# A change to a kernel

A Trainium2 kernel in raw Bass. Each change is traced through the code before it is run; then its result is given, and at the end why.

## The inputs

From the reference program:

~~~python
kernel_name = 'mk_recurrent_d1_jaxref_r4_177763'
_drawn_inputs = setup_inputs
def setup_inputs(seed: int=0):
    np.random.seed(seed)
    _w = jnp.asarray
    def _L0_attn_setup():
        import jax, jax.numpy as jnp
        import numpy as np
        D_INNER = 512
        D_STATE = 16
        DT_RANK = 128
        BATCH = 2
        SEQLEN = 512
        key = jax.random.key(seed)
        ks = jax.random.split(key, 5)
        x = jax.random.normal(ks[0], (BATCH, SEQLEN, D_INNER), dtype=jnp.float32)
        x_proj_w = jax.random.normal(ks[1], (DT_RANK + 2 * D_STATE, D_INNER), dtype=jnp.float32) * (1.0 / np.sqrt(D_INNER))
        dt_proj_w = jax.random.normal(ks[2], (D_INNER, DT_RANK), dtype=jnp.float32) * (1.0 / np.sqrt(DT_RANK))
        dt_proj_b = jax.random.normal(ks[3], (D_INNER,), dtype=jnp.float32) * 0.1
        a_init = jnp.broadcast_to(jnp.arange(1, D_STATE + 1, dtype=jnp.float32)[None, :], (D_INNER, D_STATE))
        A_log = jnp.log(a_init)
        D_param = jnp.ones((D_INNER,), dtype=jnp.float32)
        return {'x': x, 'x_proj_w': x_proj_w, 'dt_proj_w': dt_proj_w, 'dt_proj_b': dt_proj_b, 'A_log': A_log, 'D_param': D_param}
    _L0_attn_in = _L0_attn_setup()
    def _L0_ffn_setup():
        import jax, jax.numpy as jnp
        import numpy as np
        N, S, D = (8, 512, 512)
        O = 512
        E = 8
        K = 2
        key = jax.random.key(seed)
        ks = jax.random.split(key, 5)
        scale_in = 1.0 / np.sqrt(D)
        x = jax.random.normal(ks[0], (N, S, D), dtype=jnp.float32)
        gate_w = jax.random.uniform(ks[1], (D, E), dtype=jnp.float32, minval=-scale_in, maxval=scale_in)
        gate_b = jax.random.uniform(ks[2], (E,), dtype=jnp.float32, minval=-scale_in, maxval=scale_in)
        expert_w = jax.random.uniform(ks[3], (E, D, O), dtype=jnp.float32, minval=-scale_in, maxval=scale_in)
        expert_b = jax.random.uniform(ks[4], (E, O), dtype=jnp.float32, minval=-scale_in, maxval=scale_in)
        return {'x': x, 'gate_w': gate_w, 'gate_b': gate_b, 'expert_w': expert_w, 'expert_b': expert_b}
    _L0_ffn_in = _L0_ffn_setup()
    _d = {'L0_attn_x': _L0_attn_in['x'], 'L0_attn_x_proj_w': _L0_attn_in['x_proj_w'], 'L0_attn_dt_proj_w': _L0_attn_in['dt_proj_w'], 'L0_attn_dt_proj_b': _L0_attn_in['dt_proj_b'], 'L0_attn_A_log': _L0_attn_in['A_log'], 'L0_attn_D_param': _L0_attn_in['D_param'], 'L0_ffn_gate_w': _L0_ffn_in['gate_w'], 'L0_ffn_gate_b': _L0_ffn_in['gate_b'], 'L0_ffn_expert_w': _L0_ffn_in['expert_w'], 'L0_ffn_expert_b': _L0_ffn_in['expert_b']}
    _x0 = _d['L0_attn_x']
    _d['L0_attn_x'] = jax.random.normal(jax.random.fold_in(jax.random.key(seed), 1), (16, 512, 512), dtype=_x0.dtype)
    del _x0
    return _d
def setup_inputs(seed=0):
    import zlib
    import numpy as np
    out = dict(_drawn_inputs(seed))
    spreads = {'L0_attn_D_param': (1.0, 0.2)}
    factors = {}
    for name, (base, spread) in spreads.items():
        noise = np.random.default_rng([zlib.crc32(name.encode()), seed]).standard_normal(out[name].shape)
        drawn = base * np.exp(spread * noise) if base else spread * noise
        out[name] = jnp.asarray(drawn.astype(out[name].dtype))
    for name, factor in factors.items():
        out[name] = (out[name] * factor).astype(out[name].dtype)
    return out
~~~

## The kernel

This version passes the check below. Parts that the changes do not touch are left out, as marked.

~~~python
from contextlib import ExitStack
import concourse.bass as bass
from concourse import mybir
ALU = mybir.AluOpType
ACT = mybir.ActivationFunctionType
F32 = mybir.dt.float32
F32R = mybir.dt.float32r
U32 = mybir.dt.uint32
P = 128
LN_EPS = 1e-5
DA_BANKS = 3
P_SLOTS = 4
QUAD = 4
STEPS = {2: "Z1", 18: "Z2", 34: "Z3", 38: "NT0", 40: "NT1", 42: "NT2", 44: "NT3", 46: "NX1", 47: "NX2",
         49: "NG", 51: "NZ0"}
ACT_LAG = 7
DVE_LAG = 6
GATE_LAG = 6
LEAD_STEPS = ["NT0", "NT1", "NT2", "NT3", "NX1", "NX2", "NG", "NZ0"]
ORDER = list(STEPS.values())
def build(nc, x, xw, dw, db, alog, dpar, gw, gb, ew, eb, out):
    B, T, D = x.shape
    R = dw.shape[0]
    N = alog.shape[2]
    E = gw.shape[1]
    DT, TT = D // P, T // P
    UNITS = DT * N
    NQ = N // QUAD
    GROUPS = E * TT
    ADDS = (E - 1) * TT
    GROUP_AT = {4 + (g * 9) // 5: g for g in range(GROUPS)}
    ctx = ExitStack()
    with ctx:
        def sb(name, shape, dt=F32):
            return ctx.enter_context(nc.sbuf_tensor(name, shape, dt))
        def psum(name, shape):
            return ctx.enter_context(nc.psum_tensor(name, shape, F32))
        def sem(name):
            return ctx.enter_context(nc.semaphore(name))
        w_parts = nc.dram_tensor("w_parts", (E, P, 2 * DT * D), F32, kind="Internal").ap()
        bc_dram = nc.dram_tensor("bc_rows", (B, 2 * N * T), F32, kind="Internal").ap()
        scan_ps = psum("scan_ps", [P, DA_BANKS, T])
        y_ps = psum("y_ps", [P, 2, TT, P])
        exp_ps = psum("exp_ps", [P, 2, D])
        proj_ps = psum("proj_ps", [P, T])
        ident = sb("ident", [P, P])
        ones = sb("ones", [1, P])
        xw_sb = sb("xw_sb", [P, DT, R + 2 * N])
        dw_sb = sb("dw_sb", [P, D])
        db_sb = sb("db_sb", [P, DT])
        a_sb = sb("a_sb", [P, DT, N])
        dpar_sb = sb("dpar_sb", [P, DT])
        gw_sb = sb("gw_sb", [P, DT, E])
        gb_sb = sb("gb_sb", [1, E])
        EB_ROWS = 32 + E
        eb_raw = sb("eb_raw", [EB_ROWS, D])
        eb_sb = sb("eb_sb", [EB_ROWS, D], F32R)
        pick_f = sb("pick_f", [EB_ROWS, E])
        pick = sb("pick", [EB_ROWS, E], F32R)
# ... lines 60 to 67 left out
        xT = sb("xT", [P, DT, T])
# ... lines 69 to 74 left out
        delta = sb("delta", [P, 2, T])
        u_sb = sb("u_sb", [P, 2, T])
        pad = sb("pad", [P, 1])
        sp_a = sb("sp_a", [P, T])
        sp_r = sb("sp_r", [P, T])
        xD = sb("xD", [P, 2, T])
        dbx = sb("dbx", [P, 2, QUAD, T])
        p_sb = sb("p_sb", [P, P_SLOTS, T])
        logit = sb("logit", [P, TT, E])
# ... lines 84 to 91 left out
        s_sb = sb("s_sb", [P, TT, D])
# ... lines 93 to 101 left out
        const_p = sem("const_p")
# ... lines 103 to 108 left out
        proj_done = sem("proj_done")
        proj_used = sem("proj_used")
        sp_step = sem("sp_step")
        sp_ready = sem("sp_ready")
        xd_ready = sem("xd_ready")
        delta_ready = sem("delta_ready")
        u_ready = sem("u_ready")
        gate_step = sem("gate_step")
        half_ready = sem("half_ready")
        da_ready = sem("da_ready")
        dbx_ready = sem("dbx_ready")
        scanned = sem("scanned")
        p_ready = sem("p_ready")
        p_used = sem("p_used")
# ... lines 123 to 125 left out
        eb_step = sem("eb_step")
# ... lines 127 to 138 left out
        def from_start(count):
            return max(count, 0) if isinstance(count, int) else count
        def is_last(b):
            return isinstance(b, int) and b == B - 1
        def is_first(b):
            return isinstance(b, int) and b == 0
        def step_no(b, name):
            if b is None:
                return LEAD_STEPS.index(name)
            order = [s for s in ORDER if s[0] != "N"] if is_last(b) else ORDER
            return b * len(ORDER) + (len(LEAD_STEPS) + order.index(name))
        def t_copied(b, dt):
            if isinstance(b, int) and b == 0:
                return step_no(None, f"NT{dt}") + 1
            return step_no(b - 1, f"NT{dt}") + 1
        print("LEFT", nc.sbuf_bytes_remaining)
        block = ctx.enter_context(nc.Block())
        def over_batches(eng, body):
            body(0, 0)
            body(1, 1)
            with eng.Fori(1, B // 2 - 1) as i:
                body(i * 2, 0)
                body(i * 2 + 1, 1)
            body(B - 2, 0)
            body(B - 1, 1)
        @block.sync
        def _(sp):
            def load_x(b):
                sp.dma_start(xn[:], x[bass.ds(b, 1)].rearrange("a (t p) d -> p (a t) d", p=P)).then_inc(x_in, 16)
            def send_bc(b, no):
                sp.wait_ge(proj_used, no + 1)
                sp.dma_start(bc_dram[bass.ds(b, 1), :].rearrange("a (r t) -> (a r) t", t=T),
                             bc_row[:]).then_inc(bc_out, 16)
# ... lines 172 to 183 left out
            def keep_parts(e):
                sp.wait_ge(wl_done, (e + 1) * DT)
                sp.dma_start(w_parts[e], w_sb[:, e % 2].rearrange("p h c o -> p (h c o)").bitcast(F32)).then_inc(w_kept[e % 2], 16)
            load_x(0)
            for dst, src in ((xw_sb[:], xw.rearrange("(c k) r -> k c r", k=P)), (dw_sb[:], dw),
                             (db_sb[:], db), (a_sb[:], alog), (dpar_sb[:], dpar),
                             (gw_sb[:], gw.rearrange("(c k) e -> k c e", k=P)), (gb_sb[:], gb),
                             (eb_raw[0:E, :], eb), (eb_raw[32:32 + E, :], eb)):
                sp.dma_start(dst, src).then_inc(w_const, 16)
            sp.wait_ge(proj_done, step_no(None, "NT3") + 1)
            load_x(1)
            send_bc(0, step_no(None, "NX2"))
            sp.wait_ge(bc_out, 16)
            for q in range(NQ):
                load_bc(0, q, "b")
# ... lines 199 to 207 left out
            def batch(b, par):
                if is_first(b):
                    for e in range(E):
                        load_raw(e)
                        keep_parts(e)
                    more_input(b)
                else:
                    for tt in range(2):
                        load_xo(b - 1, tt)
                    for e in range(2, E):
                        sp.wait_ge(e_done, b * GROUPS + (e - 1) * TT)
                        load_w(e)
                        if e == 3:
                            for tt in range(2):
                                store(b - 1, tt)
                                load_xo(b - 1, tt + 2)
                        if e == 4:
                            for tt in range(2, TT):
                                store(b - 1, tt)
                        if e == 6 and not is_last(b):
                            more_input(b)
                if not is_last(b):
                    sp.wait_ge(bc_out, (b + 2) * 16)
                    for q in range(NQ):
                        sp.wait_ge(dbx_ready, b * DT * NQ + (DT - 1) * NQ + q + 1)
                        load_bc(b + 1, q, "b")
                        sp.wait_ge(p_ready, b * UNITS + (DT - 1) * N + (q + 1) * QUAD)
                        load_bc(b + 1, q, "c")
                    for e in range(2):
                        sp.wait_ge(e_done, (b + 1) * GROUPS - (1 - e) * TT)
                        if is_first(b):
                            sp.wait_ge(w_kept[e], E // 2 * 16)
                        load_w(e)
            def more_input(b):
                if not (isinstance(b, int) and b == B - 2):
                    sp.wait_ge(proj_done, step_no(b, "NT3") + 1)
                    load_x(b + 2)
                send_bc(b + 1, step_no(b, "NX2"))
            over_batches(sp, batch)
            for tt in range(2):
                load_xo(B - 1, tt)
# ... lines 249 to 254 left out
                sp.wait_ge(out_st[tt], B * 2 * 16)
        @block.gpsimd
        def _(pool):
            nc.gpsimd.memset(ones[:], 1.0).then_inc(const_p, 1)
            nc.gpsimd.memset(ident[:], 0.0).then_inc(const_p, 1)
            nc.gpsimd.memset(pick_f[:], 0.0).then_inc(const_p, 1)
            for e in range(E):
                nc.gpsimd.memset(iota[:, e:e + 1], float(e)).then_inc(const_p, 1)
            pool.wait_ge(const_p, 3 + E)
            nc.gpsimd.affine_select(out=ident[:], in_=ident[:], compare_op=ALU.not_equal, fill=1.0,
                                    base=0, pattern=[[-1, P]], channel_multiplier=1).then_inc(const_p, 1)
            for half_no in range(2):
                pool.wait_ge(const_p, 4 + E + half_no)
                nc.gpsimd.affine_select(out=pick_f[:], in_=pick_f[:], compare_op=ALU.not_equal, fill=1.0,
                                        base=-32 * half_no, pattern=[[-1, E]],
                                        channel_multiplier=1).then_inc(const_p, 1)
            def dbx_quad(b, j):
                dt, q = j // NQ, j % NQ
# ... lines 273 to 280 left out
            def gate_value(b, tt):
                if tt % 2 == 0:
                    pool.wait_ge(sig_ready, b * 2 + tt // 2 + 1)
                nc.gpsimd.tensor_tensor(acc[:, tt], acc[:, tt], sig[:, tt % 2], ALU.mult).then_inc(g_ready, 1)
            def add_x(b, tt):
                pool.wait_ge(sg_done, b * TT + tt + 1)
                pool.wait_ge(xo_in[tt % 2], (b * 2 + tt // 2 + 1) * 16)
                nc.gpsimd.tensor_tensor(xo[:, tt % 2], xo[:, tt % 2], s_sb[:, tt], ALU.add).then_inc(out_sum, 1)
            def batch(b, par):
                for j in range(DT * NQ):
                    dbx_quad(b, j)
                    if not is_first(b):
                        if j in (2, 3):
                            gate_value(b - 1, 2 * (j - 2))
                            gate_value(b - 1, 2 * (j - 2) + 1)
                        if j in (4, 5, 6, 7):
                            add_x(b - 1, j - 4)
            over_batches(pool, batch)
            for tt in range(TT):
                gate_value(B - 1, tt)
# ... lines 301 to 303 left out
        def _(act):
# ... lines 305 to 309 left out
            def copy_t(b, dt, no):
                act.wait_ge(proj_done, no + 1)
                if dt == 0:
                    act.wait_ge(u_ready, b * DT)
                    act.wait_ge(xd_ready, b * DT)
                    act.wait_ge(xl_ready, b * DT)
                nc.scalar.activation(xT[:, dt, :], proj_ps[:], ACT.Copy).then_inc(proj_used, 1)
            def split_x(b, dt):
                act.wait_ge(proj_used, t_copied(b, dt))
                act.wait_ge(e_done, b * GROUPS)
                act.wait_ge(xl_ready, from_start((b - 1) * DT + dt + 1))
                nc.scalar.activation(xh[:, dt, :], xT[:, dt, :], ACT.Copy).then_inc(xh_ready, 1)
            def copy_dun(no):
                act.wait_ge(proj_done, no + 1)
                nc.scalar.activation(dun[:], proj_ps[:], ACT.Copy).then_inc(proj_used, 1)
            def copy_bc(b, no):
                act.wait_ge(proj_done, no + 1)
                act.wait_ge(bc_out, b * 16)
                nc.scalar.activation(bc_row[:], proj_ps[0:2 * N, :], ACT.Copy).then_inc(proj_used, 1)
            def softplus(b, dt, no):
                k = b * DT + dt
                act.wait_ge(proj_done, no + 1)
                act.wait_ge(delta_ready, k)
                bias = db_sb[:, dt:dt + 1]
                nc.scalar.activation(sp_a[:], proj_ps[:], ACT.Abs, bias=bias).then_inc(sp_step, 1)
                nc.scalar.activation(sp_r[:], proj_ps[:], ACT.Relu, bias=bias).then_inc(proj_used, 1)
                act.wait_ge(sp_step, k * 2 + 1)
                nc.scalar.activation(sp_a[:], sp_a[:], ACT.Exp, scale=-1.0).then_inc(sp_step, 1)
                act.wait_ge(proj_used, t_copied(b, dt))
                act.wait_ge(p_used, from_start((k - 2) * N + 1))
                nc.scalar.activation(xD[:, dt % 2, :], xT[:, dt, :], ACT.Copy,
                                     scale=dpar_sb[:, dt:dt + 1]).then_inc(xd_ready, 1)
                act.wait_ge(sp_step, k * 2 + 2)
                nc.scalar.activation(sp_a[:], sp_a[:], ACT.Ln, bias=1.0).then_inc(sp_ready, 1)
            def da_unit(b, par, j):
                dt, n = j // N, j % N
                u = b * UNITS + j
                if n == 0:
                    act.wait_ge(delta_ready, b * DT + dt + 1)
                back = DA_BANKS if j >= DA_BANKS else (1 if j == 0 else DA_BANKS + 1)
                act.wait_ge(p_ready, from_start(u - back + 1))
                nc.scalar.activation(scan_ps[:, j % DA_BANKS, :], delta[:, dt % 2, :], ACT.Exp,
                                     scale=a_sb[:, dt, n:n + 1]).then_inc(da_ready, 1)
            def copy_y(b, dt):
                k = b * DT + dt
                act.wait_ge(p_used, (k + 1) * N)
                act.wait_ge(out_sum, b * TT)
                nc.scalar.activation(s_sb[:, :, dt * P:(dt + 1) * P], y_ps[:, dt % 2], ACT.Copy).then_inc(y_used, 1)
            def expert_relu(b, par, g):
                e, tt = g // TT, g % TT
                G = b * GROUPS + g
# ... lines 361 to 373 left out
            def sigmoid(b, pair, part):
                c = (b * 2 + pair) * 2
                src = acc[:, 2 * pair:2 * pair + 2]
                if part == 0:
                    act.wait_ge(e_added, (b + 1) * ADDS)
                    act.wait_ge(g_ready, b * TT + 2 * pair)
                    nc.scalar.activation(sig[:], src, ACT.Exp, scale=-1.0).then_inc(sig_step, 1)
                if part == 1:
                    act.wait_ge(sig_step, c + 1)
                    nc.scalar.activation(sig[:], sig[:], ACT.Ln, bias=1.0).then_inc(sig_step, 1)
                if part == 2:
                    act.wait_ge(sig_step, c + 2)
                    nc.scalar.activation(sig[:], sig[:], ACT.Exp, scale=-1.0).then_inc(sig_ready, 1)
# ... lines 387 to 390 left out
            act.wait_ge(w_const, 9 * 16)
            nc.scalar.activation(a_sb[:], a_sb[:], ACT.Exp).then_inc(a_exp, 1)
            for dt in range(DT):
                copy_t(0, dt, step_no(None, f"NT{dt}"))
            copy_dun(step_no(None, "NX1"))
            copy_bc(0, step_no(None, "NX2"))
            softplus(0, 0, step_no(None, "NZ0"))
            act.wait_ge(a_ready, 1)
            def batch(b, par):
                nxt = not is_last(b)
                for j in range(UNITS):
                    if j == 20 and nxt:
                        ln_root(b + 1)
                    name = STEPS.get(j - ACT_LAG + 1)
                    if name and (nxt or name[0] != "N"):
                        no = step_no(b, name)
                        if name[:2] == "NT":
                            copy_t(b + 1, int(name[2]), no)
                        elif name == "NX1":
                            copy_dun(no)
                        elif name == "NX2":
                            copy_bc(b + 1, no)
                        elif name == "NZ0":
                            softplus(b + 1, 0, no)
                        elif name[0] == "Z":
                            softplus(b, int(name[1]), no)
                    if j - ACT_LAG in GROUP_AT:
                        expert_relu(b, par, GROUP_AT[j - ACT_LAG])
                    if j - ACT_LAG + UNITS in GROUP_AT and not is_first(b):
                        expert_relu(b - 1, 1 - par, GROUP_AT[j - ACT_LAG + UNITS])
                    if j == 2:
                        for dt in range(DT):
                            split_x(b, dt)
                    if j == 7 and not is_first(b):
                        copy_y(b - 1, DT - 1)
                    if j % N == 12 and j >= N:
                        copy_y(b, j // N - 1)
                    if not is_first(b) and 7 <= j < 13:
                        sigmoid(b - 1, (j - 7) // 3, (j - 7) % 3)
                    da_unit(b, par, j)
            over_batches(act, batch)
            for j in range(ACT_LAG):
# ... lines 433 to 439 left out
        def _(dve):
            def ln_stats(b, tt):
                dve.wait_ge(x_in, (b + 1) * 16)
                nc.vector.bn_stats(stats[:, tt, :], xn[:, tt, :]).then_inc(bn_done if tt == TT - 1 else bn_part, 1)
# ... lines 444 to 470 left out
            def delta_u(b, dt):
                k = b * DT + dt
                dve.wait_ge(sp_ready, k + 1)
                dve.wait_ge(proj_used, t_copied(b, dt))
                dve.wait_ge(da_ready, from_start((k - 1) * N))
                nc.vector.tensor_tensor(delta[:, dt % 2, :], sp_a[:], sp_r[:], ALU.add).then_inc(delta_ready, 1)
                dve.wait_ge(delta_ready, k + 1)
                dve.wait_ge(dbx_ready, from_start((k - 1) * NQ))
                nc.vector.tensor_tensor(u_sb[:, dt % 2, :], delta[:, dt % 2, :], xT[:, dt, :],
                                        ALU.mult).then_inc(u_ready, 1)
# ... lines 481 to 491 left out
                dve.wait_ge(wh_done, e * DT + c + 1)
                nc.vector.tensor_tensor(w_sb[:, e % 2, 1, c, :], xo[:, c % 2], high.bitcast(F32),
                                        ALU.subtract).then_inc(wl_done, 1)
            GATE_CHAIN = 4
            def gate(b, par, no):
                dve.wait_ge(proj_done, no + 1)
                nc.vector.tensor_copy(logit[:], proj_ps[:, 0:TT * E].rearrange("p (t e) -> p t e", e=E)
                                      ).then_inc(proj_used, 1)
                dve.wait_ge(proj_used, no + 1)
                nc.vector.memset(pad[:], 0.0)
                c = b * GATE_CHAIN
                for tt in range(TT):
                    last = nc.vector.max(top[:, tt, :], logit[:, tt, :])
                last.then_inc(gate_step, 1)
                dve.wait_ge(gate_step, c + 1)
                nc.vector.memset(pad[:], 0.0)
                for tt in range(TT):
                    last = nc.vector.max_index(topi[:, tt, :], top[:, tt, :], logit[:, tt, :])
                last.then_inc(gate_step, 1)
                dve.wait_ge(gate_step, c + 2)
                nc.vector.tensor_copy(topf[:], topi[:]).then_inc(gate_step, 1)
                dve.wait_ge(gate_step, c + 3)
                for tt in range(TT):
                    for s in range(2):
                        last = nc.vector.tensor_scalar(hot[:, s, tt, :], iota[:], topf[:, tt, s:s + 1], 0.5,
                                                       ALU.is_equal, ALU.mult)
                last.then_inc(gate_step, 1)
                dve.wait_ge(gate_step, c + 4)
                dve.wait_ge(e_used, from_start((b - 1) * GROUPS))
                nc.vector.tensor_tensor(half[:, par], hot[:, 0], hot[:, 1], ALU.add).then_inc(half_ready, 1)
            def scan(b, j):
                u = b * UNITS + j
# ... lines 524 to 529 left out
            def times_c(b, j):
                dt, n = j // N, j % N
                u = b * UNITS + j
                dve.wait_ge(scanned, u + 1)
                if dt == 0 and n % QUAD == 0:
                    dve.wait_ge(c_in[n // QUAD], (b + 1) * 16)
                dve.wait_ge(p_used, from_start(u - P_SLOTS + 1))
                nc.vector.tensor_tensor(p_sb[:, j % P_SLOTS, :], scan_ps[:, j % DA_BANKS, :], c_sb[:, n, :],
                                        ALU.mult).then_inc(p_ready, 1)
            def expert_add(b, g):
                tt = g % TT
# ... lines 541 to 544 left out
            def times_g(b, tt):
                dve.wait_ge(y_used, (b + 1) * DT)
                dve.wait_ge(g_ready, b * TT + tt + 1)
                nc.vector.tensor_tensor(s_sb[:, tt], s_sb[:, tt], acc[:, tt], ALU.mult).then_inc(sg_done, 1)
            TIMES_G_AT = (10, 11, 12, 14)
            for tt in range(TT):
                ln_stats(0, tt)
            ln_var(0)
            ln_newton(0)
            for tt in range(TT):
                ln_apply(0, tt)
            dve.wait_ge(a_exp, 1)
            nc.vector.tensor_scalar(a_sb[:], a_sb[:], -1.0, None, ALU.mult).then_inc(a_ready, 1)
            dve.wait_ge(const_p, 6 + E)
            nc.vector.tensor_copy(pick[:], pick_f[:]).then_inc(eb_step, 1)
            nc.vector.memset(eb_sb[:].bitcast(F32), 0.0).then_inc(eb_step, 1)
            dve.wait_ge(eb_step, 2)
            dve.wait_ge(w_const, 9 * 16)
            for lo in (0, 32):
                nc.vector.tensor_copy(eb_sb[lo:lo + E, :], eb_raw[lo:lo + E, :]).then_inc(eb_step, 1)
            dve.wait_ge(eb_step, 4)
            nc.vector.tensor_tensor(eb_sb[32:32 + E, :], eb_raw[32:32 + E, :], eb_sb[32:32 + E, :].bitcast(F32),
                                    ALU.subtract).then_inc(eb_step, 1)
            gate(0, 0, step_no(None, "NG"))
            delta_u(0, 0)
            def batch(b, par):
                nxt = not is_last(b)
                for j in range(UNITS):
# ... lines 573 to 590 left out
                        if j >= 10 and (j - 3) % 7 < DT and (j - 3) // 7 < E:
                            split_w((j - 3) // 7, (j - 3) % 7)
                    name = STEPS.get(j - GATE_LAG)
                    if name == "NG" and nxt:
                        gate(b + 1, 1 - par, step_no(b, name))
                    name = STEPS.get(j - DVE_LAG)
                    if name and name[0] == "Z":
# ... lines 598 to 616 left out
        def _(pe):
            def bank_free(no):
                pe.wait_ge(proj_used, no)
            def turn_x(b, dt, no):
# ... lines 621 to 624 left out
                for tt in range(TT):
                    last = nc.tensor.matmul(proj_ps[:, tt * P:(tt + 1) * P], xn[:, tt, dt * P:(dt + 1) * P],
                                            ident[:], start=True, stop=True, is_transpose=True)
                last.then_inc(proj_done, 1)
            def x_proj(lo, hi, no):
                bank_free(no)
                for c in range(DT):
                    last = nc.tensor.matmul(proj_ps[0:hi - lo, :], xw_sb[:, c, lo:hi], xT[:, c, :],
                                            start=(c == 0), stop=(c == DT - 1))
                last.then_inc(proj_done, 1)
            def dt_proj(dt, no):
                bank_free(no)
                nc.tensor.matmul(proj_ps[:], dw_sb[:, dt * P:(dt + 1) * P], dun[:],
                                 start=True, stop=True).then_inc(proj_done, 1)
            def gate(no):
                bank_free(no)
                for tt in range(TT):
                    dst = proj_ps[:, tt * E:(tt + 1) * E]
                    for c in range(DT):
                        nc.tensor.matmul(dst, xT[:, c, tt * P:(tt + 1) * P], gw_sb[:, c, :],
                                         start=(c == 0), stop=False)
                    last = nc.tensor.matmul(dst, ones[:], gb_sb[:], start=False, stop=True)
                last.then_inc(proj_done, 1)
            def expert(b, g):
                e, tt = g // TT, g % TT
                if g == 0:
                    pe.wait_ge(xl_ready, (b + 1) * DT)
                if tt == 0 and is_first(b):
                    pe.wait_ge(wl_done, (e + 1) * DT)
# ... lines 654 to 665 left out
            def add_y(b, j):
                dt, n = j // N, j % N
                k = b * DT + dt
                y = y_ps[:, dt % 2]
                if n == 0:
                    pe.wait_ge(y_used, from_start(k - 1))
                    pe.wait_ge(xd_ready, k + 1)
                    for tt in range(TT):
                        nc.tensor.matmul(y[:, tt, :], xD[:, dt % 2, tt * P:(tt + 1) * P], ident[:],
                                         start=(tt == 0), stop=False, is_transpose=True, skip_group_check=True)
                pe.wait_ge(p_ready, b * UNITS + j + 1)
                for tt in range(TT):
                    last = nc.tensor.matmul(y[:, tt, :], p_sb[:, j % P_SLOTS, tt * P:(tt + 1) * P], ident[:],
                                            start=False, stop=(n == N - 1), is_transpose=True,
                                            skip_group_check=True)
                last.then_inc(p_used, 1)
            def steps_for(name, b, no):
                if name[:2] == "NT":
                    turn_x(b, int(name[2]), no)
                elif name == "NX1":
                    x_proj(0, R, no)
                elif name == "NX2":
                    x_proj(R, R + 2 * N, no)
                elif name == "NG":
                    gate(no)
                elif name == "NZ0":
                    dt_proj(0, no)
            pe.wait_ge(const_p, 6 + E)
            pe.wait_ge(eb_step, 5)
            for name in LEAD_STEPS:
                if name == "NX1":
                    pe.wait_ge(w_const, 9 * 16)
                steps_for(name, 0, step_no(None, name))
            def batch(b, par):
                for j in range(UNITS):
                    name = STEPS.get(j)
                    if name and name[0] == "N":
                        if not is_last(b):
                            steps_for(name, b + 1, step_no(b, name))
                    elif name:
                        dt_proj(int(name[1]), step_no(b, name))
                    if j in GROUP_AT:
                        expert(b, GROUP_AT[j])
                    add_y(b, j)
            over_batches(pe, batch)
_SHAPES = {"out": (16, 512, 512)}
def kernel(L0_attn_x, L0_attn_x_proj_w, L0_attn_dt_proj_w, L0_attn_dt_proj_b, L0_attn_A_log, L0_attn_D_param,
# ... lines 713 to 717 left out
    def lay(a):
        return np.ascontiguousarray(a)
# ... lines 720 to 735 left out
    args = [nc.dram_tensor(f"in_{n}", a.shape, mb.dt.from_np(a.dtype), kind="ExternalInput").ap()
            for n, a in arrays.items()]
    out = nc.dram_tensor("out", _SHAPES["out"], mb.dt.float32, kind="ExternalOutput").ap()
# ... lines 739 to 742 left out
~~~

## The check

Each version is built for the chip and then run in the instruction-level simulator with its race detector on. The run must end, and the outputs must be finite and agree with the reference within bounds. A version can fail by a data race, a semaphore race, a deadlock, NaN or inf, wrong values, a read of memory that it has not written, or a refusal by the build. The simulator fills memory that was never written with NaN and refuses most reads of bytes that still belong to an earlier tile. The race detector takes semaphore waits and drains, with what follows from them, as order. Queue order serves between TensorE's matmuls and transposes, except in the row-tile case below; on another engine it does not order a compute instruction's write after an earlier compute instruction's read, whatever the distance. It also counts as data races, when nothing orders them, two engines on one PSUM bank and 32-partition quadrant, reads included; two matmuls from different row tiles of one tiling mode into one bank and quadrant; and two Pool instructions in which different Q7 cores both read or both write the same 16 partitions, the cores being counted from each operand's start partition. A wait on an engine's compute instruction covers its earlier compute instructions. Most reads of SBUF or PSUM bytes last written under another tensor's name are refused, padding included.

## Change 1, to the kernel above

~~~diff
--- before.py
+++ after.py
@@ -9,14 +9,20 @@
 P = 128
 LN_EPS = 1e-5
 DA_BANKS = 3
-P_SLOTS = 4
+P_SLOTS = 6
 QUAD = 4
-STEPS = {2: "Z1", 18: "Z2", 34: "Z3", 38: "NT0", 40: "NT1", 42: "NT2", 44: "NT3", 46: "NX1", 47: "NX2",
-         49: "NG", 51: "NZ0"}
+STEPS = {2: "Z1", 18: "Z2", 34: "Z3", 38: "NT0", 40: "NT1", 42: "NT2", 44: "NT3", 45: "NX0", 47: "NX1",
+         49: "NR", 50: "NS", 52: "NZ0"}
 ACT_LAG = 7
 DVE_LAG = 6
+XD_AT = 4
 GATE_LAG = 6
-LEAD_STEPS = ["NT0", "NT1", "NT2", "NT3", "NX1", "NX2", "NG", "NZ0"]
+EXPERTS_FROM = 4
+Y_AT = 7
+SIG_AT = 7
+G_AT = 2
+TIMES_G_AT = (10, 11, 12, 14)
+LEAD_STEPS = ["NT0", "NT1", "NT2", "NT3", "NX0", "NX1", "NR", "NS", "NZ0"]
 ORDER = list(STEPS.values())
 def build(nc, x, xw, dw, db, alog, dpar, gw, gb, ew, eb, out):
     B, T, D = x.shape
@@ -28,7 +34,8 @@
     NQ = N // QUAD
     GROUPS = E * TT
     ADDS = (E - 1) * TT
-    GROUP_AT = {4 + (g * 9) // 5: g for g in range(GROUPS)}
+    PROJ = R + 2 * N + E
+    GROUP_AT = {EXPERTS_FROM + (g * 9) // 5: g for g in range(GROUPS)}
     ctx = ExitStack()
     with ctx:
         def sb(name, shape, dt=F32):
@@ -44,16 +51,13 @@
         exp_ps = psum("exp_ps", [P, 2, D])
         proj_ps = psum("proj_ps", [P, T])
         ident = sb("ident", [P, P])
-        ones = sb("ones", [1, P])
-        xw_sb = sb("xw_sb", [P, DT, R + 2 * N])
+        xwg_sb = sb("xwg_sb", [P, DT, R + 2 * N + E])
         dw_sb = sb("dw_sb", [P, D])
         db_sb = sb("db_sb", [P, DT])
         a_sb = sb("a_sb", [P, DT, N])
         dpar_sb = sb("dpar_sb", [P, DT])
-        gw_sb = sb("gw_sb", [P, DT, E])
-        gb_sb = sb("gb_sb", [1, E])
+        gb_sb = sb("gb_sb", [P, E])
         EB_ROWS = 32 + E
-        eb_raw = sb("eb_raw", [EB_ROWS, D])
         eb_sb = sb("eb_sb", [EB_ROWS, D], F32R)
         pick_f = sb("pick_f", [EB_ROWS, E])
         pick = sb("pick", [EB_ROWS, E], F32R)
@@ -75,9 +79,8 @@
         delta = sb("delta", [P, 2, T])
         u_sb = sb("u_sb", [P, 2, T])
         pad = sb("pad", [P, 1])
-        sp_a = sb("sp_a", [P, T])
-        sp_r = sb("sp_r", [P, T])
-        xD = sb("xD", [P, 2, T])
+        xD = sb("xD", [P, T])
+        tok = sb("tok", [P, TT, R + 2 * N + E])
         dbx = sb("dbx", [P, 2, QUAD, T])
         p_sb = sb("p_sb", [P, P_SLOTS, T])
         logit = sb("logit", [P, TT, E])
@@ -111,6 +114,7 @@
         sp_step = sem("sp_step")
         sp_ready = sem("sp_ready")
         xd_ready = sem("xd_ready")
+        xd_used = sem("xd_used")
         delta_ready = sem("delta_ready")
         u_ready = sem("u_ready")
         gate_step = sem("gate_step")
@@ -151,7 +155,8 @@
             if isinstance(b, int) and b == 0:
                 return step_no(None, f"NT{dt}") + 1
             return step_no(b - 1, f"NT{dt}") + 1
-        print("LEFT", nc.sbuf_bytes_remaining)
+        def back(j, ring):
+            return ring if j >= ring else j + UNITS - max(i for i in range(UNITS) if i % ring == j)
         block = ctx.enter_context(nc.Block())
         def over_batches(eng, body):
             body(0, 0)
@@ -185,14 +190,15 @@
                 sp.wait_ge(wl_done, (e + 1) * DT)
                 sp.dma_start(w_parts[e], w_sb[:, e % 2].rearrange("p h c o -> p (h c o)").bitcast(F32)).then_inc(w_kept[e % 2], 16)
             load_x(0)
-            for dst, src in ((xw_sb[:], xw.rearrange("(c k) r -> k c r", k=P)), (dw_sb[:], dw),
+            for dst, src in ((xwg_sb[:, :, 0:R + 2 * N], xw.rearrange("(c k) r -> k c r", k=P)), (dw_sb[:], dw),
                              (db_sb[:], db), (a_sb[:], alog), (dpar_sb[:], dpar),
-                             (gw_sb[:], gw.rearrange("(c k) e -> k c e", k=P)), (gb_sb[:], gb),
-                             (eb_raw[0:E, :], eb), (eb_raw[32:32 + E, :], eb)):
+                             (xwg_sb[:, :, R + 2 * N:], gw.rearrange("(c k) e -> k c e", k=P)),
+                             (gb_sb[:], gb.rearrange("a e -> (a e)").partition_broadcast(P)),
+                             (s_sb[0:E, 0, :], eb), (s_sb[32:32 + E, 0, :], eb)):
                 sp.dma_start(dst, src).then_inc(w_const, 16)
             sp.wait_ge(proj_done, step_no(None, "NT3") + 1)
             load_x(1)
-            send_bc(0, step_no(None, "NX2"))
+            send_bc(0, step_no(None, "NS"))
             sp.wait_ge(bc_out, 16)
             for q in range(NQ):
                 load_bc(0, q, "b")
@@ -242,7 +248,7 @@
                 if not (isinstance(b, int) and b == B - 2):
                     sp.wait_ge(proj_done, step_no(b, "NT3") + 1)
                     load_x(b + 2)
-                send_bc(b + 1, step_no(b, "NX2"))
+                send_bc(b + 1, step_no(b, "NS"))
             over_batches(sp, batch)
             for tt in range(2):
                 load_xo(B - 1, tt)
@@ -255,16 +261,15 @@
                 sp.wait_ge(out_st[tt], B * 2 * 16)
         @block.gpsimd
         def _(pool):
-            nc.gpsimd.memset(ones[:], 1.0).then_inc(const_p, 1)
             nc.gpsimd.memset(ident[:], 0.0).then_inc(const_p, 1)
             nc.gpsimd.memset(pick_f[:], 0.0).then_inc(const_p, 1)
             for e in range(E):
                 nc.gpsimd.memset(iota[:, e:e + 1], float(e)).then_inc(const_p, 1)
-            pool.wait_ge(const_p, 3 + E)
+            pool.wait_ge(const_p, 2 + E)
             nc.gpsimd.affine_select(out=ident[:], in_=ident[:], compare_op=ALU.not_equal, fill=1.0,
                                     base=0, pattern=[[-1, P]], channel_multiplier=1).then_inc(const_p, 1)
             for half_no in range(2):
-                pool.wait_ge(const_p, 4 + E + half_no)
+                pool.wait_ge(const_p, 3 + E + half_no)
                 nc.gpsimd.affine_select(out=pick_f[:], in_=pick_f[:], compare_op=ALU.not_equal, fill=1.0,
                                         base=-32 * half_no, pattern=[[-1, E]],
                                         channel_multiplier=1).then_inc(const_p, 1)
@@ -290,11 +295,11 @@
                 for j in range(DT * NQ):
                     dbx_quad(b, j)
                     if not is_first(b):
-                        if j in (2, 3):
-                            gate_value(b - 1, 2 * (j - 2))
-                            gate_value(b - 1, 2 * (j - 2) + 1)
-                        if j in (4, 5, 6, 7):
-                            add_x(b - 1, j - 4)
+                        if j in (G_AT, G_AT + 1):
+                            gate_value(b - 1, 2 * (j - G_AT))
+                            gate_value(b - 1, 2 * (j - G_AT) + 1)
+                        if G_AT + 2 <= j < G_AT + 2 + TT:
+                            add_x(b - 1, j - G_AT - 2)
             over_batches(pool, batch)
             for tt in range(TT):
                 gate_value(B - 1, tt)
@@ -319,6 +324,12 @@
                 act.wait_ge(e_done, b * GROUPS)
                 act.wait_ge(xl_ready, from_start((b - 1) * DT + dt + 1))
                 nc.scalar.activation(xh[:, dt, :], xT[:, dt, :], ACT.Copy).then_inc(xh_ready, 1)
+            def copy_tok(b, pair, no):
+                act.wait_ge(proj_done, no + 1)
+                act.wait_ge(half_ready, b)
+                nc.scalar.activation(tok[:, 2 * pair:2 * pair + 2, :],
+                                     proj_ps[:, 0:2 * PROJ].rearrange("p (t r) -> p t r", r=PROJ),
+                                     ACT.Copy).then_inc(proj_used, 1)
             def copy_dun(no):
                 act.wait_ge(proj_done, no + 1)
                 nc.scalar.activation(dun[:], proj_ps[:], ACT.Copy).then_inc(proj_used, 1)
@@ -329,25 +340,27 @@
             def softplus(b, dt, no):
                 k = b * DT + dt
                 act.wait_ge(proj_done, no + 1)
-                act.wait_ge(delta_ready, k)
+                act.wait_ge(da_ready, from_start((k - 1) * N))
+                act.wait_ge(dbx_ready, from_start((k - 1) * NQ))
                 bias = db_sb[:, dt:dt + 1]
-                nc.scalar.activation(sp_a[:], proj_ps[:], ACT.Abs, bias=bias).then_inc(sp_step, 1)
-                nc.scalar.activation(sp_r[:], proj_ps[:], ACT.Relu, bias=bias).then_inc(proj_used, 1)
+                exp_part, max_part = u_sb[:, dt % 2, :], delta[:, dt % 2, :]
+                nc.scalar.activation(exp_part, proj_ps[:], ACT.Abs, bias=bias).then_inc(sp_step, 1)
+                nc.scalar.activation(max_part, proj_ps[:], ACT.Relu, bias=bias).then_inc(proj_used, 1)
                 act.wait_ge(sp_step, k * 2 + 1)
-                nc.scalar.activation(sp_a[:], sp_a[:], ACT.Exp, scale=-1.0).then_inc(sp_step, 1)
+                nc.scalar.activation(exp_part, exp_part, ACT.Exp, scale=-1.0).then_inc(sp_step, 1)
+                act.wait_ge(sp_step, k * 2 + 2)
+                nc.scalar.activation(exp_part, exp_part, ACT.Ln, bias=1.0).then_inc(sp_ready, 1)
+            def times_d(b, dt):
                 act.wait_ge(proj_used, t_copied(b, dt))
-                act.wait_ge(p_used, from_start((k - 2) * N + 1))
-                nc.scalar.activation(xD[:, dt % 2, :], xT[:, dt, :], ACT.Copy,
+                act.wait_ge(xd_used, b * DT + dt)
+                nc.scalar.activation(xD[:], xT[:, dt, :], ACT.Copy,
                                      scale=dpar_sb[:, dt:dt + 1]).then_inc(xd_ready, 1)
-                act.wait_ge(sp_step, k * 2 + 2)
-                nc.scalar.activation(sp_a[:], sp_a[:], ACT.Ln, bias=1.0).then_inc(sp_ready, 1)
             def da_unit(b, par, j):
                 dt, n = j // N, j % N
                 u = b * UNITS + j
                 if n == 0:
                     act.wait_ge(delta_ready, b * DT + dt + 1)
-                back = DA_BANKS if j >= DA_BANKS else (1 if j == 0 else DA_BANKS + 1)
-                act.wait_ge(p_ready, from_start(u - back + 1))
+                act.wait_ge(p_ready, from_start(u - back(j, DA_BANKS) + 1))
                 nc.scalar.activation(scan_ps[:, j % DA_BANKS, :], delta[:, dt % 2, :], ACT.Exp,
                                      scale=a_sb[:, dt, n:n + 1]).then_inc(da_ready, 1)
             def copy_y(b, dt):
@@ -392,8 +405,10 @@
             nc.scalar.activation(a_sb[:], a_sb[:], ACT.Exp).then_inc(a_exp, 1)
             for dt in range(DT):
                 copy_t(0, dt, step_no(None, f"NT{dt}"))
-            copy_dun(step_no(None, "NX1"))
-            copy_bc(0, step_no(None, "NX2"))
+            for pair in range(2):
+                copy_tok(0, pair, step_no(None, f"NX{pair}"))
+            copy_dun(step_no(None, "NR"))
+            copy_bc(0, step_no(None, "NS"))
             softplus(0, 0, step_no(None, "NZ0"))
             act.wait_ge(a_ready, 1)
             def batch(b, par):
@@ -406,14 +421,18 @@
                         no = step_no(b, name)
                         if name[:2] == "NT":
                             copy_t(b + 1, int(name[2]), no)
-                        elif name == "NX1":
+                        elif name[:2] == "NX":
+                            copy_tok(b + 1, int(name[2]), no)
+                        elif name == "NR":
                             copy_dun(no)
-                        elif name == "NX2":
+                        elif name == "NS":
                             copy_bc(b + 1, no)
                         elif name == "NZ0":
                             softplus(b + 1, 0, no)
                         elif name[0] == "Z":
                             softplus(b, int(name[1]), no)
+                    if j % N == XD_AT:
+                        times_d(b, j // N)
                     if j - ACT_LAG in GROUP_AT:
                         expert_relu(b, par, GROUP_AT[j - ACT_LAG])
                     if j - ACT_LAG + UNITS in GROUP_AT and not is_first(b):
@@ -421,12 +440,12 @@
                     if j == 2:
                         for dt in range(DT):
                             split_x(b, dt)
-                    if j == 7 and not is_first(b):
+                    if j == Y_AT and not is_first(b):
                         copy_y(b - 1, DT - 1)
                     if j % N == 12 and j >= N:
                         copy_y(b, j // N - 1)
-                    if not is_first(b) and 7 <= j < 13:
-                        sigmoid(b - 1, (j - 7) // 3, (j - 7) % 3)
+                    if not is_first(b) and SIG_AT <= j < SIG_AT + 6:
+                        sigmoid(b - 1, (j - SIG_AT) // 3, (j - SIG_AT) % 3)
                     da_unit(b, par, j)
             over_batches(act, batch)
             for j in range(ACT_LAG):
@@ -473,7 +492,8 @@
                 dve.wait_ge(sp_ready, k + 1)
                 dve.wait_ge(proj_used, t_copied(b, dt))
                 dve.wait_ge(da_ready, from_start((k - 1) * N))
-                nc.vector.tensor_tensor(delta[:, dt % 2, :], sp_a[:], sp_r[:], ALU.add).then_inc(delta_ready, 1)
+                nc.vector.tensor_tensor(delta[:, dt % 2, :], delta[:, dt % 2, :], u_sb[:, dt % 2, :],
+                                        ALU.add).then_inc(delta_ready, 1)
                 dve.wait_ge(delta_ready, k + 1)
                 dve.wait_ge(dbx_ready, from_start((k - 1) * NQ))
                 nc.vector.tensor_tensor(u_sb[:, dt % 2, :], delta[:, dt % 2, :], xT[:, dt, :],
@@ -492,31 +512,31 @@
                 dve.wait_ge(wh_done, e * DT + c + 1)
                 nc.vector.tensor_tensor(w_sb[:, e % 2, 1, c, :], xo[:, c % 2], high.bitcast(F32),
                                         ALU.subtract).then_inc(wl_done, 1)
-            GATE_CHAIN = 4
+            GATE_CHAIN = 5
             def gate(b, par, no):
-                dve.wait_ge(proj_done, no + 1)
-                nc.vector.tensor_copy(logit[:], proj_ps[:, 0:TT * E].rearrange("p (t e) -> p t e", e=E)
-                                      ).then_inc(proj_used, 1)
                 dve.wait_ge(proj_used, no + 1)
+                c = b * GATE_CHAIN
+                nc.vector.tensor_tensor(logit[:], tok[:, :, R + 2 * N:],
+                                        gb_sb[:].unsqueeze(1).to_broadcast([P, TT, E]), ALU.add).then_inc(gate_step, 1)
+                dve.wait_ge(gate_step, c + 1)
                 nc.vector.memset(pad[:], 0.0)
-                c = b * GATE_CHAIN
                 for tt in range(TT):
                     last = nc.vector.max(top[:, tt, :], logit[:, tt, :])
                 last.then_inc(gate_step, 1)
-                dve.wait_ge(gate_step, c + 1)
+                dve.wait_ge(gate_step, c + 2)
                 nc.vector.memset(pad[:], 0.0)
                 for tt in range(TT):
                     last = nc.vector.max_index(topi[:, tt, :], top[:, tt, :], logit[:, tt, :])
                 last.then_inc(gate_step, 1)
-                dve.wait_ge(gate_step, c + 2)
+                dve.wait_ge(gate_step, c + 3)
                 nc.vector.tensor_copy(topf[:], topi[:]).then_inc(gate_step, 1)
-                dve.wait_ge(gate_step, c + 3)
+                dve.wait_ge(gate_step, c + 4)
                 for tt in range(TT):
                     for s in range(2):
                         last = nc.vector.tensor_scalar(hot[:, s, tt, :], iota[:], topf[:, tt, s:s + 1], 0.5,
                                                        ALU.is_equal, ALU.mult)
                 last.then_inc(gate_step, 1)
-                dve.wait_ge(gate_step, c + 4)
+                dve.wait_ge(gate_step, c + 5)
                 dve.wait_ge(e_used, from_start((b - 1) * GROUPS))
                 nc.vector.tensor_tensor(half[:, par], hot[:, 0], hot[:, 1], ALU.add).then_inc(half_ready, 1)
             def scan(b, j):
@@ -533,7 +553,7 @@
                 dve.wait_ge(scanned, u + 1)
                 if dt == 0 and n % QUAD == 0:
                     dve.wait_ge(c_in[n // QUAD], (b + 1) * 16)
-                dve.wait_ge(p_used, from_start(u - P_SLOTS + 1))
+                dve.wait_ge(p_used, from_start(u - back(j, P_SLOTS) + 1))
                 nc.vector.tensor_tensor(p_sb[:, j % P_SLOTS, :], scan_ps[:, j % DA_BANKS, :], c_sb[:, n, :],
                                         ALU.mult).then_inc(p_ready, 1)
             def expert_add(b, g):
@@ -546,7 +566,6 @@
                 dve.wait_ge(y_used, (b + 1) * DT)
                 dve.wait_ge(g_ready, b * TT + tt + 1)
                 nc.vector.tensor_tensor(s_sb[:, tt], s_sb[:, tt], acc[:, tt], ALU.mult).then_inc(sg_done, 1)
-            TIMES_G_AT = (10, 11, 12, 14)
             for tt in range(TT):
                 ln_stats(0, tt)
             ln_var(0)
@@ -555,17 +574,17 @@
                 ln_apply(0, tt)
             dve.wait_ge(a_exp, 1)
             nc.vector.tensor_scalar(a_sb[:], a_sb[:], -1.0, None, ALU.mult).then_inc(a_ready, 1)
-            dve.wait_ge(const_p, 6 + E)
+            dve.wait_ge(const_p, 5 + E)
             nc.vector.tensor_copy(pick[:], pick_f[:]).then_inc(eb_step, 1)
             nc.vector.memset(eb_sb[:].bitcast(F32), 0.0).then_inc(eb_step, 1)
             dve.wait_ge(eb_step, 2)
             dve.wait_ge(w_const, 9 * 16)
             for lo in (0, 32):
-                nc.vector.tensor_copy(eb_sb[lo:lo + E, :], eb_raw[lo:lo + E, :]).then_inc(eb_step, 1)
+                nc.vector.tensor_copy(eb_sb[lo:lo + E, :], s_sb[lo:lo + E, 0, :]).then_inc(eb_step, 1)
             dve.wait_ge(eb_step, 4)
-            nc.vector.tensor_tensor(eb_sb[32:32 + E, :], eb_raw[32:32 + E, :], eb_sb[32:32 + E, :].bitcast(F32),
+            nc.vector.tensor_tensor(eb_sb[32:32 + E, :], s_sb[32:32 + E, 0, :], eb_sb[32:32 + E, :].bitcast(F32),
                                     ALU.subtract).then_inc(eb_step, 1)
-            gate(0, 0, step_no(None, "NG"))
+            gate(0, 0, step_no(None, "NX1"))
             delta_u(0, 0)
             def batch(b, par):
                 nxt = not is_last(b)
@@ -591,7 +610,7 @@
                         if j >= 10 and (j - 3) % 7 < DT and (j - 3) // 7 < E:
                             split_w((j - 3) // 7, (j - 3) % 7)
                     name = STEPS.get(j - GATE_LAG)
-                    if name == "NG" and nxt:
+                    if name == "NX1" and nxt:
                         gate(b + 1, 1 - par, step_no(b, name))
                     name = STEPS.get(j - DVE_LAG)
                     if name and name[0] == "Z":
@@ -626,25 +645,24 @@
                     last = nc.tensor.matmul(proj_ps[:, tt * P:(tt + 1) * P], xn[:, tt, dt * P:(dt + 1) * P],
                                             ident[:], start=True, stop=True, is_transpose=True)
                 last.then_inc(proj_done, 1)
-            def x_proj(lo, hi, no):
+            def x_proj_gate(pair, no):
                 bank_free(no)
-                for c in range(DT):
-                    last = nc.tensor.matmul(proj_ps[0:hi - lo, :], xw_sb[:, c, lo:hi], xT[:, c, :],
-                                            start=(c == 0), stop=(c == DT - 1))
+                for tt in (2 * pair, 2 * pair + 1):
+                    for c in range(DT):
+                        last = nc.tensor.matmul(proj_ps[:, (tt % 2) * PROJ:(tt % 2 + 1) * PROJ],
+                                                xT[:, c, tt * P:(tt + 1) * P], xwg_sb[:, c, :],
+                                                start=(c == 0), stop=(c == DT - 1))
+                last.then_inc(proj_done, 1)
+            def turn_tok(lo, hi, no):
+                bank_free(no)
+                for tt in range(TT):
+                    last = nc.tensor.matmul(proj_ps[0:hi - lo, tt * P:(tt + 1) * P], tok[:, tt, lo:hi],
+                                            ident[:], start=True, stop=True, is_transpose=True)
                 last.then_inc(proj_done, 1)
             def dt_proj(dt, no):
                 bank_free(no)
                 nc.tensor.matmul(proj_ps[:], dw_sb[:, dt * P:(dt + 1) * P], dun[:],
                                  start=True, stop=True).then_inc(proj_done, 1)
-            def gate(no):
-                bank_free(no)
-                for tt in range(TT):
-                    dst = proj_ps[:, tt * E:(tt + 1) * E]
-                    for c in range(DT):
-                        nc.tensor.matmul(dst, xT[:, c, tt * P:(tt + 1) * P], gw_sb[:, c, :],
-                                         start=(c == 0), stop=False)
-                    last = nc.tensor.matmul(dst, ones[:], gb_sb[:], start=False, stop=True)
-                last.then_inc(proj_done, 1)
             def expert(b, g):
                 e, tt = g // TT, g % TT
                 if g == 0:
@@ -669,31 +687,34 @@
                 y = y_ps[:, dt % 2]
                 if n == 0:
                     pe.wait_ge(y_used, from_start(k - 1))
-                    pe.wait_ge(xd_ready, k + 1)
-                    for tt in range(TT):
-                        nc.tensor.matmul(y[:, tt, :], xD[:, dt % 2, tt * P:(tt + 1) * P], ident[:],
-                                         start=(tt == 0), stop=False, is_transpose=True, skip_group_check=True)
                 pe.wait_ge(p_ready, b * UNITS + j + 1)
                 for tt in range(TT):
                     last = nc.tensor.matmul(y[:, tt, :], p_sb[:, j % P_SLOTS, tt * P:(tt + 1) * P], ident[:],
-                                            start=False, stop=(n == N - 1), is_transpose=True,
+                                            start=(n == 0 and tt == 0), stop=(n == N - 1), is_transpose=True,
                                             skip_group_check=True)
                 last.then_inc(p_used, 1)
+                if n == N - 2:
+                    pe.wait_ge(xd_ready, k + 1)
+                    for tt in range(TT):
+                        last = nc.tensor.matmul(y[:, tt, :], xD[:, tt * P:(tt + 1) * P], ident[:],
+                                                start=False, stop=False, is_transpose=True,
+                                                skip_group_check=True)
+                    last.then_inc(xd_used, 1)
             def steps_for(name, b, no):
                 if name[:2] == "NT":
                     turn_x(b, int(name[2]), no)
-                elif name == "NX1":
-                    x_proj(0, R, no)
-                elif name == "NX2":
-                    x_proj(R, R + 2 * N, no)
-                elif name == "NG":
-                    gate(no)
+                elif name[:2] == "NX":
+                    x_proj_gate(int(name[2]), no)
+                elif name == "NR":
+                    turn_tok(0, R, no)
+                elif name == "NS":
+                    turn_tok(R, R + 2 * N, no)
                 elif name == "NZ0":
                     dt_proj(0, no)
-            pe.wait_ge(const_p, 6 + E)
+            pe.wait_ge(const_p, 5 + E)
             pe.wait_ge(eb_step, 5)
             for name in LEAD_STEPS:
-                if name == "NX1":
+                if name == "NX0":
                     pe.wait_ge(w_const, 9 * 16)
                 steps_for(name, 0, step_no(None, name))
             def batch(b, par):
~~~

### Trace

1. Hunks in order.
 - Constants: `P_SLOTS` 4 to 6; `STEPS` re-keyed with `NX0, NX1, NR, NS`; new `XD_AT = 4`, `Y_AT`, `SIG_AT`, `G_AT`; `LEAD_STEPS` has 9 names.
 - Buffers: `xw_sb` and `gw_sb` merge into `xwg_sb` [P,4,168]; `ones`, `eb_raw`, `sp_a`, `sp_r` go; `gb_sb` becomes [P,E]; `xD` shrinks to [P,T]; `tok` [P,4,168] is new; semaphore `xd_used` is new; helper `back` is new.
 - SP: constant loads into `xwg_sb`, broadcast `gb_sb`, and `s_sb` as staging; `send_bc` on `NS`.
 - Pool: one memset fewer, `const_p` counts down by one; indices named.
 - ACT: `copy_tok` is new; `softplus` works in `u_sb` and `delta`; `times_d` is split out; `da_unit` uses `back`.
 - DVE: `delta_u` in place; `gate` reads `tok`; `GATE_CHAIN = 5`; `times_c` uses `back`.
 - PE: `x_proj_gate`, `turn_tok`; `add_y` starts its group on `p_sb` and adds `xD` at n = 14.

2. Slot ring. Sizes: DT = 4, N = 16, UNITS = 64, NQ = 4. `back(j, 6)` gives 4 for j = 0..3 (last holders 60..63), 10 for j = 4, 5 (holders 58, 59), else 6. For u = 68 the wait is `p_used` ≥ 59, so unit 58 is finished. `back(j, 3)` gives 1, 4, 4 and then 3, the same numbers as the removed expression. This closes on `dve.wait_ge(p_used, from_start(u - back(j, P_SLOTS) + 1))`.

3. Step counts. `ORDER` has 12 names and the lead has 9. Each PE step increments `proj_done` once; each ACT consumer (`copy_t`, `copy_tok`, `copy_dun`, `copy_bc`, `softplus`) increments `proj_used` once. `gate` no longer increments it, and no step of its own remains for it. The counts agree.

4. Constants. Nine loads still raise `w_const` to 9 * 16. `const_p` reaches 2 + E, then 3 + E, 4 + E, 5 + E; PE and DVE wait for 5 + E. Could `copy_y` overwrite the `s_sb` staging before DVE reads it? It waits for `p_used`, and PE issues nothing before `pe.wait_ge(eb_step, 5)`, so DVE's reads come first. Their bytes were written under the name `s_sb`.

5. `proj_ps` as token rows. Two groups of 168 columns take 336 of 512 fp32 in one bank. Group two's start clears the bank's written-bits, which the Trainium skill's PSUM page says leaves data intact, and group one is complete by then. `turn_tok` reads `tok` after `pe.wait_ge(proj_used, no)`, which includes both `copy_tok` pairs. A rewrite of `tok` waits on `half_ready` and a later `proj_done`, covering DVE and PE readers.

6. `softplus` in `u_sb` and `delta`. For k the slot was last held by k - 2. `da_ready` ≥ (k - 1) * 16 covers ACT's own reads of `delta`; `dbx_ready` ≥ (k - 1) * 4 counts the quads of k - 2. For k = 4 that is 48 units and 12 quads. The body of `dbx_quad` is left out, so its own waits are not judged. The chain Abs, Exp, Ln is separated by `sp_step` waits; DVE's add is separated from its overwrite of `u_sb` by `delta_ready`.

7. `add_y`. At n = 0, tt = 0 the start clears the bank's bits; tt = 1..3 then overwrite, and later units add. The `xD` transposes come after unit 14 and before unit 15, so `copy_y`'s wait for (k + 1) * N covers them. One `xD` buffer: `times_d` waits `xd_used` ≥ k, raised by PE at unit 14 of k - 1.

8. Where does `times_d` fall against the other readers and writers of `xT`? The line `if j % N == XD_AT: times_d(b, j // N)` fires on ACT at j = 4, 20, 36, 52. Formerly this copy sat inside `softplus`: dt = 0 ran in the lead (or under `NZ0`), and Z1, Z2, Z3 under keys 2, 18, 34, thus ACT j = 8, 24, 40.

9. `copy_t(b + 1, dt)` fires where `STEPS.get(j - ACT_LAG + 1)` is `NT0..NT3`, keys 38, 40, 42, 44, so ACT j = 44, 46, 48, 50. `xT` has one buffer, [P, DT, T], with no batch dimension. Hence the fourth `times_d`, at j = 52, comes two trips after `xT[:, 3, :]` would have been replaced. Is there a wait that guards it?

10. There is: `copy_t` keeps, under `if dt == 0`, the line `act.wait_ge(xd_ready, b * DT)`, with the argument b being the next batch. Batch 0, j = 44: the call is `copy_t(1, 0, no)`, so the wait is `xd_ready` ≥ 4.

11. Who increments `xd_ready`? In the changed code only `times_d`, by 1. Before j = 44 in batch 0 ACT has issued it at j = 4, 20, 36: value 3. The lead no longer supplies one, because the lead's `softplus(0, 0, ...)` lost its `xD` part. The fourth increment belongs to j = 52 on the same ACT queue, behind the blocked wait. No other engine increments this semaphore.

12. Can ACT pass the wait? Its instruction stream is in order: the wait at j = 44 precedes the issue of j = 52. It therefore waits on an increment that it alone can make later. In consequence `da_ready` stops at 44 units, DVE's scan runs out of decay tiles, PE's `add_y` runs out of `p_ready`, and SP's later waits starve.

13. Is batch 0's j = 44 reached at all? `times_d(0, 1)` at j = 20 needs `xd_used` ≥ 1 from PE unit 14; `times_d(0, 2)` at j = 36 needs 2 from unit 30. On the printed lines PE gets there: its Z2 step at j = 18 needs `proj_used` for Z1, given at ACT j = 8. Z3's `dbx_ready` ≥ 8 needs quads from dt 0 and 1 only. Nothing printed stops ACT sooner, and an earlier stop would also be a hang.

14. Space: 4 KiB of `sp_a`/`sp_r`, 2 KiB of `xD` and 2 KiB of `eb_raw` leave; two p slots (4 KiB) and `tok` (2,688 bytes) arrive, so the total falls.

15. Weighing: the ring, step counts, staging and PSUM groups close. The `xd_ready` wait is unsatisfiable in batch 0 on every schedule. It precedes the stale read of `xT[:, 3, :]` at j = 52, which is never executed. The forecast is a deadlock on ACT at `copy_t(1, 0)`.

Verdict before the run: it deadlocks (chance of passing: 2 in 100).

### Result

The version deadlocked.

~~~text
DeadlockException: Deadlock detected!
simulate(): machine quiescent with 16 timeline(s) still parked — deadlock:
  Core 0: ACT waits for an instruction of its own.
  The program has branches, so an instruction said to be still to come may never run.
  Core 0: ACT is stuck at I-1523 (EventSemaphore, just before kernel.py:321): xd_ready (Sem128) is 3 and must be >= 4. ACT I-1572 (Activation, kernel.py:356) would add 1, but comes 27 instructions after this wait, on the same engine; 20 more instructions would add to it.
  Core 0: PE is stuck at I-8923 (Matmult, kernel.py:645): proj_used (Sem125) is 12 and must be >= 13. ACT I-1524 (Activation, kernel.py:321) would add 1, but comes 1 instruction after I-1523, where ACT is stuck; 59 more ins
~~~

## Trying a fix

Step 11 found this fault: `xd_ready` is 3 and must be >= 4 at the first `copy_t`, and the missing increment is ACT's own, 27 instructions on. PE's stop, `proj_used` 12 below 13, follows: it wants that copy. The fourth `times_d` must precede `copy_t`.

~~~diff
--- before.py
+++ after.py
@@ -16,5 +16,5 @@
 ACT_LAG = 7
 DVE_LAG = 6
-XD_AT = 4
+XD_AT = (4, 20, 36, 44)
 GATE_LAG = 6
 EXPERTS_FROM = 4
@@ -415,4 +415,6 @@
                 nxt = not is_last(b)
                 for j in range(UNITS):
+                    if j in XD_AT:
+                        times_d(b, XD_AT.index(j))
                     if j == 20 and nxt:
                         ln_root(b + 1)
@@ -432,6 +434,4 @@
                         elif name[0] == "Z":
                             softplus(b, int(name[1]), no)
-                    if j % N == XD_AT:
-                        times_d(b, j // N)
                     if j - ACT_LAG in GROUP_AT:
                         expert_relu(b, par, GROUP_AT[j - ACT_LAG])
@@ -694,5 +694,5 @@
                                             skip_group_check=True)
                 last.then_inc(p_used, 1)
-                if n == N - 2:
+                if n == XD_AT[0]:
                     pe.wait_ge(xd_ready, k + 1)
                     for tt in range(TT):
~~~

The fourth `times_d` now precedes `copy_t` at ACT j = 44. It needs `xd_used` for dt = 2, formerly raised after PE unit 46, behind steps awaiting the new copies. Unit 36 now raises it, before PE's `NT0` at 38, which `copy_t` awaits anyway. Each `xD` refill still follows its reader, and counts and space are unchanged. The remaining risk is a hidden fault in the token rows, the in-place `softplus` or left-out DVE scheduling; the printed waits close. Chance of passing: 85 in 100.

The patched version passed the check.

The pass bears out the new order: the fourth `times_d` ahead of `copy_t`, and its `xd_used` count raised in time. It cures the fault, though the patched version was not run on a chip, and no hunk ran alone. The cause's "at the first `copy_t`" is false: the lead makes four such calls; the stuck one is `copy_t(1, 0)`. Given up is the late `xD` add at n = 14. A two-slot `xD` could let that add stay at n = 14 (not run), but the fourth `times_d` would still have to come before `copy_t`.

## Why change 1 failed

An in-order stream cannot pass a wait whose missing increment it issues only later and no other engine makes; the order of the code settles this. Before the change, `softplus` wrote `xD` in the lead for dt 0 and at ACT j = 8, 24, 40 for dt 1 to 3, so all four increments were issued before j = 44. A chip would hang as well (not run).

The trace in hindsight. Steps 9 to 12 decided it: copies at ACT j = 44 to 50, the wait for 4, and the missing increment on the same queue. Step 12 is wrong about PE: the message shows it stopped at a transpose in `turn_x` (NT1, PE j = 40) on `proj_used`, not in `add_y` for want of `p_ready`; the verdict does not rest on that. The result settles step 13's doubt: ACT did reach j = 44, so the left-out `dbx_quad` lines, also set aside in step 6, did not stop it earlier. The second fault named in steps 9 and 15, the read of a replaced `xT[:, 3, :]` at j = 52, was never executed; the patched version does not have it, since its last `times_d` of a batch comes at j = 44, ahead of `copy_t` in the same trip.

To carry over. When a producer is moved to a later trip of an engine's loop, recount its semaphore at every wait on that same engine, and check that the increments which a wait needs from that engine are issued ahead of it. Check also that what the moved producer itself waits for does not depend on anything behind that producer.
